# A change to a kernel

A Trainium2 kernel in Tile for eight cores. Each change is traced through the code before it is run; then its result is given, and at the end why.

## The inputs

From the reference program:

~~~python
kernel_name = 'mk_adaln_d1_jaxref_r8_b50e1b'
_drawn_inputs = setup_float32
def setup_float32(seed: int=0):
    np.random.seed(seed)
    _w = jnp.asarray
    def _L0_attn_setup():
        import jax, jax.numpy as jnp
        import numpy as np
        import math
        EPS_LN = 1e-05
        SCALE = 16.0
        def layer_norm(x, g):
            mean = jnp.mean(x, axis=-1, keepdims=True)
            var = jnp.var(x, axis=-1, keepdims=True)
            return (x - mean) * jax.lax.rsqrt(var + EPS_LN) * g
        def l2norm(t):
            n = jnp.linalg.norm(t, axis=-1, keepdims=True)
            return t / jnp.maximum(n, 1e-12)
        key = jax.random.key(0)
        ks = jax.random.split(key, 4)
        b, n, dim, h, dh = (4, 256, 128, 8, 64)
        inner = h * dh
        x = jax.random.normal(ks[0], (b, n, dim), dtype=jnp.float32)
        Wq = jax.random.normal(ks[1], (dim, inner), dtype=jnp.float32) * dim ** (-0.5)
        Wkv = jax.random.normal(ks[2], (dim, 2 * dh), dtype=jnp.float32) * dim ** (-0.5)
        Wout = jax.random.normal(ks[3], (inner, dim), dtype=jnp.float32) * inner ** (-0.5)
        norm_g = jnp.ones((dim,), dtype=jnp.float32)
        out_norm_g = jnp.ones((dim,), dtype=jnp.float32)
        return {'x': x, 'norm_g': norm_g, 'Wq': Wq, 'Wkv': Wkv, 'Wout': Wout, 'out_norm_g': out_norm_g}
    _L0_attn_in = _L0_attn_setup()
    def _L0_ffn_setup():
        import jax, jax.numpy as jnp
        import numpy as np
        B, T, D, E = (4, 128, 128, 8)
        HD = 4 * D
        key = jax.random.key(0)
        k1, k2, k3, k4 = jax.random.split(key, 4)
        std = 0.5 * D ** (-0.5)
        bound = 3.0 ** 0.5 * std
        x = jax.random.normal(k1, (B, T, D), dtype=jnp.float32)
        router_w = jax.random.normal(k2, (E, D), dtype=jnp.float32) * 0.02
        expert_fc = jax.random.uniform(k3, (E, D, HD), dtype=jnp.float32, minval=-bound, maxval=bound)
        expert_proj = jax.random.normal(k4, (E, D, HD), dtype=jnp.float32) * 0.02
        return {'x': x, 'router_w': router_w, 'expert_fc': expert_fc, 'expert_proj': expert_proj}
    _L0_ffn_in = _L0_ffn_setup()
    _L0_c = _w((lambda *s: np.random.randn(*s).astype(np.float32) * 0.05)(8, 128))
    _L0_wmod = _w((lambda *s: np.random.randn(*s).astype(np.float32) * 0.05)(128, 6 * 128) * 128 ** (-0.5))
    _d = {'L0_attn_x': _L0_attn_in['x'], 'L0_attn_norm_g': _L0_attn_in['norm_g'], 'L0_attn_Wq': _L0_attn_in['Wq'], 'L0_attn_Wkv': _L0_attn_in['Wkv'], 'L0_attn_Wout': _L0_attn_in['Wout'], 'L0_attn_out_norm_g': _L0_attn_in['out_norm_g'], 'L0_ffn_router_w': _L0_ffn_in['router_w'], 'L0_ffn_expert_fc': _L0_ffn_in['expert_fc'], 'L0_ffn_expert_proj': _L0_ffn_in['expert_proj'], 'L0_c': _L0_c, 'L0_wmod': _L0_wmod}
    _x0 = _d['L0_attn_x']
    _d['L0_attn_x'] = jax.random.normal(jax.random.fold_in(jax.random.key(0), 1), (8, 1024, 128), dtype=_x0.dtype)
    del _x0
    return _d
def setup_float32(seed=0):
    import zlib
    import numpy as np
    out = dict(_drawn_inputs(seed))
    spreads = {'L0_attn_norm_g': (1.0, 0.2), 'L0_attn_out_norm_g': (1.0, 0.2)}
    factors = {}
    for name, (base, spread) in spreads.items():
        noise = np.random.default_rng([zlib.crc32(name.encode()), seed]).standard_normal(out[name].shape)
        drawn = base * np.exp(spread * noise) if base else spread * noise
        out[name] = jnp.asarray(drawn.astype(out[name].dtype))
    for name, factor in factors.items():
        out[name] = (out[name] * factor).astype(out[name].dtype)
    return out
def setup_inputs():
    return {k: jnp.asarray(v).astype(jnp.bfloat16) for k, v in setup_float32(0).items()}
~~~

## The kernel

This version passes the check below. Parts that the changes do not touch are left out, as marked.

~~~python
import math
from collections import deque
from contextlib import ExitStack
import ml_dtypes
import numpy as np
from concourse import mybir
BF = mybir.dt.bfloat16
F32 = mybir.dt.float32
I16 = mybir.dt.int16
I32 = mybir.dt.int32
ACT = mybir.ActivationFunctionType
ALU = mybir.AluOpType
# ... lines 13 to 16 left out
NB = 4
CAP = 64
# ... lines 19 to 22 left out
def _consts():
    ident = np.eye(128, dtype=np.float32)
    upper = np.triu(np.ones((128, 128), np.float32))
    center = ident - 1.0 / 128.0
# ... lines 27 to 32 left out
    a = np.concatenate([ident, center, upper, sel, rev, part1, pad], axis=1)
    return a.astype(ml_dtypes.bfloat16)
class Handle:
    slot = None
# ... lines 37 to 51 stand in the diff
        self.ev[name] = Handle("dma", time)
    def place(self, task):
        op, prev = task[3], task[4]
        deps = ([prev] if prev is not None else []) if op.deps is None else op.deps
        deps = [self.ev.get(d) if isinstance(d, str) else d for d in deps]
        if None in deps:
            return None
        slot = 0.0
        if op.alloc:
            n, rel = self.pools[op.alloc]
            if len(rel) >= n:
                if rel[len(rel) - n] is None:
                    return None
# ... lines 65 to 70 stand in the diff
        return best
    def run(self):
        live = []
        while True:
            for task in self.tasks:
                task[3] = next(task[2], None)
                if task[3] is not None:
                    live.append(task)
            self.tasks = []
            if not live:
                return
            live.sort(key=lambda k: (k[0], k[1]))
# ... lines 83 to 96 stand in the diff
                rel.append(None)
            for f in op.free:
                p, i = (self.ev[f] if isinstance(f, str) else f).slot
                self.pools[p][1][i] = h.end
            if op.sig:
                self.ev[op.sig] = h
# ... lines 103 to 107 left out
def dv(n, ptr=0, mode=1):
    return 0.07 + n / (960.0 * mode) + 0.06 * ptr
def ac_(n, ap=0):
    return 0.07 + n / 1200.0 + 0.093 * ap
def pe(cols, mm=1, sw=0):
    return max(cols / 2000.0, 0.028 * mm) + 0.11 * sw
def po(n):
    return 0.1 + n * 0.002
def kernel(tc, ins, outs):
# ... lines 117 to 119 left out
    table = nc.inline_tensor(_consts(), name="ctab")
    itable = nc.inline_tensor(np.tile(np.arange(1, 513, dtype=np.int16), (128, 1)), name="itab")
    V, S, G, T = nc.vector, nc.scalar, nc.gpsimd, nc.tensor
# ... lines 123 to 133 stand in the diff
            return ps_m.tile(shape, dt, name="m", tag="m")
        ccol = const("ccol", [128, 1])
        nc.sync.dma_start(out=ccol[:], in_=c[:, :].rearrange("o d -> d o"))
# ... lines 137 to 141 left out
        cons = const("cons", [128, 396])
        nc.sync.dma_start(out=cons[:], in_=table[:, :])
        ident, center, upper = cons[:, 0:128], cons[:, 128:256], cons[:, 256:384]
        sel = cons[:, 384:386]
        rev = cons[:, 386:394]
        part1 = cons[:, 394:395]
        gcol = const("gcol", [128, 1])
        nc.sync.dma_start(out=gcol[:], in_=ins["L0_attn_norm_g"][:].rearrange("(d o) -> d o", o=1))
        w0 = const("w0", [128, 640])
# ... lines 151 to 158 left out
        wout = const("wout", [128, 4, 128])
# ... lines 160 to 173 left out
        es.enter_context(tc.manual_schedule(engines={ET.PE, ET.Activation, ET.DVE, ET.Pool}))
        S.preload_act_table_set("natural_log_exp_and_others")
        order.t["A"] = 1.5
# ... lines 177 to 180 left out
        ones = const("ones", [128, 128])
        G.memset(ones[:], 1.0)
        vA = const("vA", [128, 8, 65])
        G.memset(vA[:, :, 64:65], 1.0)
        def small(name, shape, dt=F32):
            return st.tile(shape, dt, name=name)
        def evac(dst, src, eng):
            if eng == "A":
# ... lines 189 to 199 stand in the diff
        dn = const("dn", [128, 8], F32)
        alph = const("alph", [128, 8], F32)
        rsall = const("rsall", [128, NB, 4, 4], F32)
        rkall = const("rkall", [128, 8])
        a2c, s2c = const("a2c", [128, 1], F32), const("s2c", [128, 1], F32)
        gag, gbf = const("gag", [128, 128]), const("gbf", [128, 128])
        woc = const("woc", [128, 4, 128])
        pjT = const("pjT", [128, 4, 8, 128])
        rT = const("rT", [128, 8])
        partf = const("partf", [128, 1], F32)
        def first_weights():
            cl = small("cl", [128, 1])
            yield Op("V", dv(1), ["ccol"])
# ... lines 213 to 216 left out
            yield Op("V", 0.35, sig="chi")
# ... lines 218 to 220 left out
            V.tensor_tensor(chi[:], cr[:], ccol[:], ALU.mult)
            V.scalar_tensor_tensor(clo[:], cr[:], ccol[:], chi[:], ALU.mult, ALU.subtract)
            h = yield Op("P", 0.15, ["chi", "wm1"], alloc="m")
            mcol = mt([128, 2])
# ... lines 225 to 227 left out
                T.matmul(mcol[:, i : i + 1], w, clo[:], start=False, stop=True)
            yield Op("V", 0.35, [h, "cons", "wm1"], free=[h], sig="silu")
            acol = small("acol", [128, 1])
# ... lines 231 to 280 stand in the diff
            tp = mt([128, 2, 128], BF)
            for i in range(2):
                T.transpose(tp[:, i, :], z[:, i, :], ident)
            yield Op("V", dv(256), free=[h], sig=f"zT{g}")
            V.tensor_copy(zT[:, f0 : f0 + 2, :], tp[:])
        def keys(g):
# ... lines 287 to 299 stand in the diff
            yield Op("V", dv(256) + dv(128) + 2 * dv(2), sig=f"dn{g}")
            V.tensor_reduce(ss[:], sq[:, :, 0:128], AX.X, ALU.add)
            V.tensor_reduce(kn[:], sq[:, :, 128:192], AX.X, ALU.add)
# ... lines 303 to 314 stand in the diff
                kr[:].unsqueeze(2).unsqueeze(3).broadcast_to([128, 2, 2, 64]),
                ALU.mult,
            )
            h = yield Op("P", pe(256, 2), [e2], alloc="m")
            tk = mt([128, 2, 128], BF)
            for i in range(2):
                T.transpose(tk[:, i, :], kh[:, i, :, :].rearrange("p a d -> p (a d)"), ident)
            if lead:
                yield Op("A", ac_(256), [h], free=[h], sig=f"kT{g}")
            else:
                yield Op("V", dv(256), [h], free=[h], sig=f"kT{g}")
            evac(kT[:, fs, :], tk[:], "A" if lead else "V")
        def vals(g, kv, kv_h):
            fs = slice(2 * g, 2 * g + 2)
            yield Op("A", 0.2, [f"dn{g}"])
            S.activation(alph[:, fs], dn[:, fs], ACT.Ln)
            S.activation(alph[:, fs], alph[:, fs], ACT.Exp, scale=-0.5)
            yield Op("V", dv(128), free=[kv_h], sig=f"vA{g}")
            V.tensor_tensor(
                vA[:, fs, 0:64], kv[:, :, 192:256], alph[:, fs].unsqueeze(2).broadcast_to([128, 2, 64]), ALU.mult
            )
        def queries(b, pairs, lead):
            np_ = len(pairs)
            p0 = pairs[0]
# ... lines 339 to 349 stand in the diff
            sq = const(f"sq{b % 2}{p0}", [128, np_, 256])
            if lead:
# ... lines 352 to 358 stand in the diff
                e = yield Op("G", po(256 * np_), [f])
                G.tensor_tensor(sq[:], q_s[:], q_s[:], ALU.mult)
            h = yield Op("P", pe(0, 2 * np_), [e], alloc="m")
            n2 = mt([128, 2, 2 * np_])
            for i in range(np_):
                for t in range(2):
                    T.matmul(n2[:, t, 2 * i : 2 * i + 2], sq[:, i, 128 * t : 128 * t + 128], sel, start=True, stop=True)
            nq = small(f"nq{b}{p0}", [128, 2, 2 * np_])
            yield Op("V", dv(4 * np_), [h, f"dn{b}"], free=[h])
            V.scalar_tensor_tensor(
                nq[:],
                dn[:, f0 : f0 + 2].unsqueeze(2).broadcast_to([128, 2, 2 * np_]),
# ... lines 371 to 387 stand in the diff
                order.ev[f"qT{b}{p}"] = order.ev[f"qT{b}{p0}"]
            V.tensor_tensor(
# ... lines 390 to 396 stand in the diff
                T.matmul(mp[:, 128 * i : 128 * i + 128], clo[:].broadcast_to([128, 128]), wmod[:, o : o + 128], start=False, stop=True)
            for i, o in enumerate((384, 512)):
                T.matmul(mp[:, 256 + i : 257 + i], wmod[:, o : o + 128], chi[:], start=True, stop=False)
                T.matmul(mp[:, 256 + i : 257 + i], wmod[:, o : o + 128], clo[:], start=False, stop=True)
            sg = const("sg", [128, 256], F32)
            mg = const("mg", [128, 256], F32)
            yield Op("V", 0.8)
            V.tensor_scalar(a2c[:], mp[:, 257:258], 1.0, None, ALU.add)
            V.tensor_copy(s2c[:], mp[:, 256:257])
            V.tensor_scalar(sg[:], mp[:, 0:256], 0.0, 2.0, ALU.is_ge, ALU.mult)
            yield Op("V", dv(256), free=[h])
            V.scalar_tensor_tensor(mg[:], sg[:], -1.0, mp[:, 0:256], ALU.add, ALU.mult)
            yield Op("V", 2 * dv(128) + dv(256))
            V.tensor_scalar(mg[:], mg[:], 0.25, None, ALU.max)
            V.scalar_tensor_tensor(gbf[:], sg[:, 128:256], -1.0, mg[:, 128:256], ALU.add, ALU.mult)
            V.scalar_tensor_tensor(mg[:, 0:128], sg[:, 0:128], -1.0, mg[:, 0:128], ALU.add, ALU.mult)
            yield Op("V", dv(128), ["og"], sig="gates")
# ... lines 414 to 429 stand in the diff
            V.tensor_copy(rT[:], rp[:])
            for cc in range(4):
                h = yield Op("P", pe(512, 4), ["wpj"], alloc="m")
                pp = mt([128, 8, 128], BF)
                for e in range(4):
                    T.transpose(pp[:, e, :], wpj0[:, e, 128 * cc : 128 * cc + 128], ident)
                yield Op("P", pe(512, 4))
                for e in range(4, 8):
                    T.transpose(pp[:, e, :], wpj0[:, e, 128 * cc : 128 * cc + 128], ident)
                for q in range(2):
                    yield Op("V", dv(512), [h, "gates"], free=[h] if q else (), sig=f"pj{cc}")
                    V.tensor_tensor(
                        pjT[:, cc, 4 * q : 4 * q + 4, :], pp[:, 4 * q : 4 * q + 4, :],
                        gbf[:].unsqueeze(1).broadcast_to([128, 4, 128]), ALU.mult,
                    )
        units = [(b, p, j) for b in range(NB) for p in range(4) for j in range(4)]
        lead_units = [(0, p, j) for j in range(4) for p in (0, 1)]
        seq = lead_units + [u for u in units if u not in lead_units]
        s_t, pts, o_t = {}, {}, {}
        ons = [const(f"on{b}", [128, 2, 512]) for b in range(NB)]
# ... lines 450 to 456 stand in the diff
                        rows = slice(64 * a, 64 * a + 64)
                        T.matmul(
                            s[:, a, 256 * jj : 256 * jj + 256], kT[rows, 2 * j + jj, :],
                            qT[rows, p, 256 * b : 256 * b + 256], start=True, stop=True,
                        )
        def exps():
            for u in seq:
                yield Op("A", 0.91, [f"s{u}"], alloc="pt", free=[f"s{u}"], sig=f"e{u}")
                pt = pts[u] = ptp.tile([128, 2, 512], BF, name="pt")
                S.activation(pt[:], s_t.pop(u)[:], ACT.Exp, scale=16.0)
        def values():
# ... lines 468 to 474 stand in the diff
                o, pt = o_t[b, p], pts.pop(u)
                for jj in range(2):
                    for a in range(2):
                        for t in range(2):
                            k = 2 * a + t
                            i0 = 256 * jj + 128 * t
                            T.matmul(
                                o[:, k, :], pt[:, a, i0 : i0 + 128], vA[:, 2 * j + jj, :],
                                start=(j == 0 and jj == 0 and k == 0), stop=(j == 3 and jj == 1),
                                skip_group_check=True,
                            )
        def normed():
            for b in range(NB):
                for p in range(4):
                    yield Op("V", 0.5, [f"pv{(b, p, 3)}"], free=[f"pv{(b, p, 0)}"], sig=f"on{b}{p}")
                    o = o_t.pop((b, p))
                    rs = rsall[:, b, p, :]
# ... lines 492 to 501 left out
        def pick(tail, n, aps=0, vp=0, mode=1):
            v = ("V", dv(n, vp, mode))
            return [v, ("A", ac_(n, aps))] if tail else [v]
        def out_t(b):
            tail = b == NB - 1
            pool, key = (ps_s, "s") if tail else (ps_m, "m")
            for p in range(4):
                h = yield Op("P", pe(256, 2), [f"on{b}{p}", f"post{b - 2}"] if b > 1 else [f"on{b}{p}"], alloc="m")
                tp = mt([128, 2, 128], BF)
                for t in range(2):
                    T.transpose(tp[:, t, :], ons[b][:, t, 128 * p : 128 * p + 128], ident)
                h = yield Op(pick(tail and p == 3, 256), 0, free=[h], sig=f"oT{b}{p}")
                evac(oTs[b % 2][:, p, :, :], tp[:], h.eng)
# ... lines 515 to 543 left out
                (V if h.eng == "V" else G).tensor_tensor(dst, rl[:], rl[:], ALU.mult)
        def scatter_t(b, eb, csb, pmT):
            h = yield Op("P", pe(512, 4), [f"sl{b}"], alloc="m")
            sr = mt([128, 2, 128])
            for t in range(2):
                T.matmul(sr[:, t, :], csb[:, t : t + 1].broadcast_to([128, 128]), ident, start=True, stop=False)
                T.matmul(sr[:, t, :], eb[:, t : t + 1].broadcast_to([128, 128]), ident, start=False, stop=True)
            dr = const(f"dr{b % 2}", [128, 256], I16)
            yield Op("V", dv(256, 1), free=[h])
            V.tensor_scalar(dr[:], sr[:].rearrange("k t d -> k (t d)"), partf[:], None, ALU.subtract)
            yield Op("V", 4 * dv(256, 0, 4), sig=f"pmT{b}")
            for s in range(4):
                V.tensor_scalar(pmT[:, s, :], dr[:], 128.0 * s, None, ALU.is_equal)
        def flags():
            lim = small("lim", [128, 64])
# ... lines 559 to 565 stand in the diff
            h = yield Op("P", 0.05, alloc="m")
            cnt = mt([128, 72])
            T.matmul(cnt[:], ones[:], ok[:], start=True, stop=True)
            bad = small("bad", [128, 72])
            yield Op("V", 0.3, free=[h], sig="flag")
# ... lines 571 to 574 left out
        def send(src, b):
            with tc.collective(replica_groups=[list(range(8))], shared_outs=[every[b][:]], sems=1) as cc:
                (recv,) = cc.sems
                cc.remote_dma_broadcast_einops(every[b][:], src, remote_sem=recv, repeat="R p f -> S p R f")
                cc.wait_inc(recv, 16, acquire=[every[b][:]])
            nc.sync.dma_start(
# ... lines 581 to 586 stand in the diff
            pool, key = (ps_s, "s") if tail else (ps_m, "m")
            oT = oTs[i2]
            def wt(name, shape, dt=BF):
                return const(f"{name}{i2}", shape, dt)
            def alloc(shape, dt=F32):
                return pool.tile(shape, dt, name=key, tag=key)
            deps = [f"oT{b}3", "woc"]
            if b > 1:
                deps.append(f"post{b - 2}")
            h = yield Op("P", pe(1024, 8), deps, alloc=key)
# ... lines 597 to 602 left out
            yield Op("V", 0.56)
            for t in range(2):
# ... lines 605 to 611 stand in the diff
            yield Op("V", 2 * dv(128, 1), deps=None if b else [h, "gates"], free=[h])
            for t in range(2):
                V.scalar_tensor_tensor(xg[:, t, :], op[:, t, :], r[:, t : t + 1], gag[:], ALU.mult, ALU.mult)
            yield Op("V", dv(256, 0, 2) + 0.56)
            V.tensor_tensor(x2[:], xg[:], x_sb[:, 2 * b : 2 * b + 2, :], ALU.add)
            mv2 = small(f"mv2{b}", [128, 2, 2])
            b62 = small(f"b62{b}", [128, 2, 6])
            for t in range(2):
# ... lines 620 to 626 stand in the diff
            for t in range(2):
                V.tensor_scalar(z2[:, t, :], x2[:, t, :], mv2[:, t, 0:1], r2[:, t : t + 1], ALU.subtract, ALU.mult)
            h = yield Op("P", pe(256, 2), alloc=key)
            hp = alloc([128, 2, 128], BF)
            for t in range(2):
                T.transpose(hp[:, t, :], z2[:, t, :], ident)
            h2T = wt("h2T", [128, 2, 128])
            h = yield Op(pick(tail, 256, 2, 2), 0, free=[h])
            if h.eng == "A":
                S.activation(h2T[:], hp[:], ACT.Identity, scale=a2c[:], bias=s2c[:])
            else:
                V.tensor_scalar(h2T[:], hp[:], a2c[:], s2c[:], ALU.mult, ALU.add)
            h = yield Op("P", 0.06, deps=None if b else [h, "rT"], alloc=key)
# ... lines 640 to 661 left out
            yield Op("V", 0.35, free=[h], sig=f"sl{b}")
            V.tensor_scalar(eb[:], m2[:], -float(CAP), 8.0 * CAP, ALU.mult, ALU.add)
            V.tensor_tensor(mc[:], cum[:], oh[:], ALU.mult)
# ... lines 665 to 668 left out
            order.add(prio_post + 0.5, scatter_t(b, eb, csb, pmT))
            if tail:
                order.add(prio_post + 0.6, flags())
            pm = wt("pm", [128, 2, 512])
# ... lines 673 to 714 stand in the diff
                for s in range(4):
                    T.matmul(fo[:, t, :], pmT[:, s, 128 * t : 128 * t + 128], ys[:, s, :], start=(s == 0), stop=(s == 3))
            y = ys_last if tail else wt("y", [128, 256])
            yield Op("V", dv(256), [h, "flag"] if tail else None, free=[h])
            V.tensor_tensor(
                y[:, 0:256], fo[:].rearrange("k t d -> k (t d)"), x2[:].rearrange("k t d -> k (t d)"), ALU.add
# ... lines 721 to 727 stand in the diff
        order.add(-1, queries(0, (0,), True))
        order.add(-0.5, queries(0, (1,), True))
        order.add(0, exps())
# ... lines 731 to 749 stand in the diff
        fi = const("fi", [1, 1], I32)
        V.tensor_scalar(fi[:], fl[:], 0.5, None, ALU.is_gt)
        flag = nc.values_load(fi[:], min_val=0, max_val=1)
        with tc.If(flag > 0):
            for b in range(NB):
                for t in range(2):
                    f = 2 * b + t
                    on = const("r_on", [128, 512])
                    for hd in range(8):
                        p, rows = hd // 2, slice(64 * (hd % 2), 64 * (hd % 2) + 64)
                        s = ps_s.tile([128, 2, 512], F32, name="s")
                        for i in range(2):
                            T.matmul(
                                s[:, i, :], qT[rows, p, 128 * f : 128 * f + 128],
                                kT[rows, 4 * i : 4 * i + 4, :].rearrange("d f t -> d (f t)"), start=True, stop=True,
# ... lines 765 to 767 left out
                        V.tensor_scalar(m[:], m[:], -16.0, None, ALU.mult)
                        pr = const("r_p", [128, 8, 128])
                        S.activation(
                            pr[:].rearrange("k f t -> k (f t)"), s[:].rearrange("k a t -> k (a t)"), ACT.Exp,
                            scale=16.0, bias=m[:],
# ... lines 773 to 781 left out
                        rs = small("r_rs", [128, 1])
# ... lines 783 to 804 left out
                    z2 = const("r_z2", [128, 128])
# ... lines 806 to 815 left out
                    V.tensor_tensor(eq[:], eq[:], rev, ALU.mult)
# ... lines 817 to 820 left out
                    for e in range(8):
                        hh = mt([128, 4, 128])
                        for cc in range(4):
                            T.matmul(hh[:, cc, :], wfc[:, e, 128 * cc : 128 * cc + 128], h2T[:], start=True, stop=True)
                        rl = const("r_rl", [128, 4, 128])
                        V.tensor_scalar(rl[:], hh[:], 0.0, None, ALU.max)
                        V.tensor_tensor(rl[:], rl[:], rl[:], ALU.mult)
                        yp = mt([128, 128])
                        for cc in range(4):
                            T.matmul(yp[:], rl[:, cc, :], pjT[:, cc, e, :], start=(cc == 0), stop=(cc == 3))
                        V.scalar_tensor_tensor(acc[:], yp[:], oh[:, e : e + 1], acc[:], ALU.mult, ALU.add)
                    y = const(f"r_y{b}", [128, 258 if b == NB - 1 else 256])
                    V.tensor_copy(y[:, 128 * t : 128 * t + 128], acc[:])
                if b == NB - 1:
                    V.memset(y[:, 256:258], 0.0)
                send(y[:], b)
~~~

## The check

Each version is built for the chip and then run in the instruction-level simulator with its race detector on. The run must end, and the outputs must be finite and agree with the reference within bounds. A version can fail by a data race, a semaphore race, a deadlock, NaN or inf, wrong values, a read of memory that it has not written, or a refusal by the build. The simulator fills memory that was never written with NaN and refuses most reads of bytes that still belong to an earlier tile. Tile gives a tile its slot at its first write; tiles of one tag take their slots in the order in which the code first writes them, while other ready work may be reordered; a deadlock over slots is found when the kernel is built. The race detector takes semaphore waits and drains, with what follows from them, as order. Queue order serves between TensorE's matmuls and transposes, except in the row-tile case below; on another engine it does not order a compute instruction's write after an earlier compute instruction's read, whatever the distance. It also counts as data races, when nothing orders them, two engines on one PSUM bank and 32-partition quadrant, reads included; two matmuls from different row tiles of one tiling mode into one bank and quadrant; and two Pool instructions in which different Q7 cores both read or both write the same 16 partitions, the cores being counted from each operand's start partition. A wait on an engine's compute instruction covers its earlier compute instructions. Most reads of SBUF or PSUM bytes last written under another tensor's name are refused, padding included.

## Change 1, to the kernel above

~~~diff
--- before.py
+++ after.py
@@ -37,15 +37,22 @@
     def __init__(self, eng, end):
         self.eng, self.end = eng, end
 class Op:
-    def __init__(self, eng, dur, deps=None, alloc=None, free=(), sig=None):
+    def __init__(self, eng, dur, deps=None, alloc=None, free=(), sig=None, mode="full"):
+        self.mode = mode
         self.alts = eng if isinstance(eng, list) else [(eng, dur)]
         self.deps, self.alloc, self.free, self.sig = deps, alloc, free, sig
+def rank(q):
+    prio, op = q[1][0], q[1][3]
+    if q[2] == "A" and q[3] < 0.6:
+        return min(prio, -0.2)
+    return min(prio, 1.5) if op.free else prio
 class Order:
     def __init__(self, pools):
         self.t = {"P": 0.0, "A": 0.0, "V": 0.0, "G": 0.0}
         self.pools = {k: (n, []) for k, n in pools.items()}
         self.ev = {}
         self.tasks = []
+        self.mode = "full"
     def add(self, prio, gen):
         self.tasks.append([prio, len(self.tasks), gen, None, None])
     def at(self, name, time):
@@ -65,6 +72,8 @@
                 slot = rel[len(rel) - n] + HOP
         best = None
         for eng, dur in op.alts:
+            if eng == "P" and op.mode != self.mode:
+                dur += 0.11
             s = max([slot, self.t[eng]] + [d.end + (0.0 if d.eng in (eng, "dma") else HOP) for d in deps])
             if best is None or s + dur < best[0] + best[3]:
                 best = (s, task, eng, dur)
@@ -83,14 +92,16 @@
             cands = [q for q in map(self.place, live) if q]
             assert cands, [(k[0], k[3].alts, k[3].deps, k[3].alloc) for k in live]
             best = min(cands, key=lambda q: q[0])
-            for q in cands:
-                if q[2] == best[2] and q[1][0] < best[1][0] and q[0] < best[0] + 0.6 * best[3]:
+            for q in sorted(cands, key=rank):
+                if q[2] == best[2] and rank(q) < rank(best) and q[0] < best[0] + min(0.25, 0.6 * best[3]):
                     best = q
                     break
             start, task, eng, dur = best
             op = task[3]
             h = Handle(eng, start + dur)
             self.t[eng] = h.end
+            if eng == "P":
+                self.mode = op.mode
             if op.alloc:
                 rel = self.pools[op.alloc][1]
                 h.slot = (op.alloc, len(rel))
@@ -123,11 +134,11 @@
     with ExitStack() as es:
         cp = es.enter_context(tc.sbuf_pool(name="const", bufs=1))
         st = es.enter_context(tc.sbuf_pool(name="stat", bufs=1))
-        ptp = es.enter_context(tc.sbuf_pool(name="pt", bufs=8))
+        ptp = es.enter_context(tc.sbuf_pool(name="pt", bufs=16))
         ps_s = es.enter_context(tc.psum_pool(name="ps_s", bufs=2))
         ps_o = es.enter_context(tc.psum_pool(name="ps_o", bufs=1))
         ps_m = es.enter_context(tc.psum_pool(name="ps_m", bufs=3))
-        order = Order({"s": 2, "o": 1, "m": 3, "pt": 8})
+        order = Order({"s": 2, "o": 1, "m": 3, "pt": 16})
         def const(name, shape, dt=BF):
             return cp.tile(shape, dt, name=name)
         def mt(shape, dt=F32):
@@ -189,11 +200,10 @@
                 S.activation(dst, src, ACT.Copy)
             else:
                 V.tensor_copy(dst, src)
+        scol, ucol = const("scol", [128, 1]), const("ucol", [128, 1])
         chi, clo = const("chi", [128, 1]), const("clo", [128, 1])
         acw = const("acw", [128, 768])
         bq = const("bq", [128, 4], F32)
-        brow = const("brow", [128, 256])
-        G.memset(brow[:], 0.0)
         zT = const("zT", [128, 8, 128])
         kT = const("kT", [128, 8, 128])
         qT = const("qT", [128, 4, 1024])
@@ -231,50 +241,50 @@
             V.tensor_scalar(acol[:], mcol[:, 1:2], 1.0, None, ALU.add)
             aC = const("aC", [128, 128])
             V.tensor_scalar(aC[:], center, acol[:], None, ALU.mult)
-            scol = const("scol", [128, 1])
             V.tensor_copy(scol[:], mcol[:, 0:1])
             h = yield Op("P", 0.2, alloc="m")
             K = mt([128, 132])
             T.matmul(K[:, 0:128], center, aC[:], start=True, stop=True)
             T.matmul(K[:, 128:129], center, scol[:], start=True, stop=True)
-            yield Op("V", 0.5, [h, "gcol"])
+            yield Op("V", 0.45, [h, "gcol"])
             gK = const("gK", [128, 128])
             V.tensor_scalar(gK[:], K[:, 0:128], gcol[:], None, ALU.mult)
-            ucol = const("ucol", [128, 1])
             V.tensor_scalar(ucol[:], K[:, 128:129], gcol[:], None, ALU.mult)
             e = yield Op("A", ac_(128), [h], free=[h])
             S.activation(acw[:, 512:640], K[:, 0:128], ACT.Copy)
-            h = yield Op("P", 0.9, ["wkv", "wq", e], alloc="s")
+            h2 = yield Op("P", 0.12, ["wkv", e], alloc="m")
+            wk_ = mt([128, 132])
+            T.matmul(wk_[:, 0:128], gK[:], w0[:, 512:640], start=True, stop=True)
+            h = yield Op("P", 0.6, ["wq"], alloc="s")
             wp = ps_s.tile([128, 2, 512], F32, name="s")
-            T.matmul(wp[:, 1, 0:128], gK[:], w0[:, 512:640], start=True, stop=True)
-            T.matmul(wp[:, 1, 128:256], scol[:].broadcast_to([128, 128]), center, start=True, stop=True)
-            T.matmul(wp[:, 1, 256:384], ucol[:].broadcast_to([128, 128]), w0[:, 512:640], start=True, stop=True)
+            for p in range(4):
+                T.matmul(wk_[:, 128 + p : 129 + p], w0[:, 128 * p : 128 * p + 128], ucol[:], start=True, stop=True)
             T.matmul(wp[:, 0, :], gK[:], w0[:, 0:512], start=True, stop=True)
-            for p in range(4):
-                T.matmul(wp[:, 1, 384 + p : 385 + p], w0[:, 128 * p : 128 * p + 128], ucol[:], start=True, stop=True)
-            yield Op("A", ac_(128), [h], sig="acw_kv")
-            S.activation(acw[:, 640:768], wp[:, 1, 0:128], ACT.Copy)
-            e = yield Op("V", dv(256), [h], sig="brow")
-            V.tensor_copy(brow[0:1, :], wp[0:1, 1, 128:384])
-            yield Op("V", dv(4), [h], sig="bq")
-            V.tensor_copy(bq[:], wp[:, 1, 384:388])
-            yield Op("A", ac_(512), [h], free=[h], sig="acw_q")
-            S.activation(acw[:, 0:512], wp[:, 0, :], ACT.Copy)
+            yield Op("A", ac_(128), [h2], sig="acw_kv")
+            S.activation(acw[:, 640:768], wk_[:, 0:128], ACT.Copy)
+            yield Op("V", dv(4), [h], free=[h2], sig="bq")
+            V.tensor_copy(bq[:], wk_[:, 128:132])
+            yield Op("V", dv(256), [h], sig="acw_q0")
+            V.tensor_copy(acw[:, 0:256], wp[:, 0, 0:256])
+            order.add(2, late_weights(h, wp))
+        def late_weights(h, wp):
+            yield Op("A", ac_(256), ["hksq0"], free=[h], sig="acw_q1")
+            S.activation(acw[:, 256:512], wp[:, 0, 256:512], ACT.Copy)
         def tokens(g):
             f0 = 2 * g
             mv = small(f"mv0_{g}", [128, 2, 2])
             b6 = small(f"b60_{g}", [128, 2, 6])
-            yield Op("V", 0.56, ["x0" if g == 0 else "x1"])
+            yield Op("V", 0.66, ["x0"] if g == 0 else ["x1", f"z{g - 1}"])
             for i in range(2):
                 V.bn_stats(b6[:, i, :], x_sb[:, f0 + i, :])
             for i in range(2):
                 V.bn_aggr(mv[:, i, :], b6[:, i, :])
             r = small(f"r0_{g}", [128, 2])
-            yield Op("A", 0.3)
+            yield Op("A", 0.43)
             S.activation(r[:], mv[:, :, 1], ACT.Ln, bias=epst[:])
             S.activation(r[:], r[:], ACT.Exp, scale=-0.5)
             z = const(f"z{g}", [128, 2, 128])
-            yield Op("V", 2 * dv(128, 2, 4))
+            yield Op("V", 2 * dv(128, 2, 4), sig=f"z{g}")
             for i in range(2):
                 V.tensor_scalar(z[:, i, :], x_sb[:, f0 + i, :], mv[:, i, 0:1], r[:, i : i + 1], ALU.subtract, ALU.mult)
             h = yield Op("P", pe(256, 2), alloc="m")
@@ -287,13 +297,15 @@
             f0 = 2 * g
             fs = slice(f0, f0 + 2)
             lead = g == 0
-            kv_h = yield Op("P", pe(1024, 4), ["acw_kv", "brow", f"zT{g}"], alloc="m")
-            kv = mt([128, 2, 256])
+            kv_h = yield Op("P", pe(1024, 4), ["acw_kv", f"zT{g}"], alloc="s" if lead else "m")
+            kv = ps_s.tile([128, 2, 256], F32, name="s") if lead else mt([128, 2, 256])
             for i in range(2):
-                T.matmul(kv[:, i, :], zT[:, f0 + i, :], acw[:, 512:768], start=True, stop=False)
-                T.matmul(kv[:, i, :], ones[:], brow[:], start=False, stop=True)
+                T.matmul(kv[:, i, 0:128], zT[:, f0 + i, :], acw[:, 512:640], start=True, stop=False)
+                T.matmul(kv[:, i, 0:128], scol[:].broadcast_to([128, 128]), center, start=False, stop=True)
+                T.matmul(kv[:, i, 128:256], zT[:, f0 + i, :], acw[:, 640:768], start=True, stop=False)
+                T.matmul(kv[:, i, 128:256], ucol[:].broadcast_to([128, 128]), w0[:, 512:640], start=False, stop=True)
             sq = const(f"hksq{g}", [128, 2, 192])
-            yield Op("A", ac_(384))
+            yield Op("A", ac_(384), sig=f"hksq{g}")
             S.activation(sq[:], kv[:, :, 0:192], ACT.Square)
             ss = small(f"ss{g}", [128, 2])
             kn = small(f"kn{g}", [128, 2])
@@ -303,12 +315,12 @@
             V.tensor_scalar(dn[:, fs], ss[:], 1.0 / 128.0, EPS, ALU.mult, ALU.add)
             V.scalar_tensor_tensor(kn[:], dn[:, fs], 1e-24, kn[:], ALU.mult, ALU.max)
             kr = small(f"kr{g}", [128, 2])
-            e = yield Op("A", 0.3)
+            e = yield Op("A", 0.43)
             S.activation(kr[:], kn[:], ACT.Ln, scale=2.0**20)
             S.activation(kr[:], kr[:], ACT.Exp, scale=-0.5, bias=k10[:])
             kh = const(f"kh{g}", [128, 2, 2, 64])
             e2 = yield Op("V", dv(256), [e], sig=f"kh{g}")
-            order.add(0.5 if lead else 3, vals(g, kv, kv_h))
+            order.add(2.6, vals(g, kv, kv_h))
             V.tensor_tensor(
                 kh[:],
                 kv[:, :, 128:192].unsqueeze(2).broadcast_to([128, 2, 2, 64]),
@@ -339,11 +351,12 @@
             f0 = 2 * b
             cols = slice(256 * b, 256 * b + 256)
             zt = zT[:, f0 : f0 + 2, :].rearrange("p f t -> p (f t)")
-            deps = ["acw_q", f"zT{b}"]
+            deps = [f"acw_q{p0 // 2}", f"zT{b}"]
             if b:
                 deps.append("qT02" if b == 1 else f"qT{b - 1}{p0}")
-            h = yield Op("P", pe(256 * np_, np_), deps, alloc="m")
-            qp = mt([128, np_, 256])
+            po_ = p0 == 0 and lead
+            h = yield Op("P", pe(256 * np_, np_), deps, alloc="o" if po_ else "m")
+            qp = ps_o.tile([128, np_, 256], F32, name="o") if po_ else mt([128, np_, 256])
             for i, p in enumerate(pairs):
                 T.matmul(qp[:, i, :], acw[:, 128 * p : 128 * p + 128], zt, start=True, stop=True)
             q_s = const(f"q_s{b % 2}{p0}", [128, np_, 256])
@@ -352,7 +365,7 @@
                 e = yield Op("A", np_ * ac_(256, 1), [h, "bq"])
                 for i, p in enumerate(pairs):
                     S.activation(sq[:, i, :], qp[:, i, :], ACT.Square, bias=bq[:, p : p + 1])
-            f = yield Op("V", np_ * dv(256, 1), [h, "bq"], free=[h])
+            f = yield Op("V", np_ * dv(256, 1), [h, e, "bq"] if lead else [h, "bq"], free=[h])
             for i, p in enumerate(pairs):
                 V.tensor_scalar(q_s[:, i, :], qp[:, i, :], bq[:, p : p + 1], None, ALU.add)
             if not lead:
@@ -371,17 +384,29 @@
                 1e-24 / 256.0, n2[:], ALU.mult, ALU.max,
             )
             rq = small(f"rq{b}{p0}", [128, 2, 2 * np_], BF)
-            yield Op("A", 0.3)
+            yield Op("A", 0.43)
             S.activation(nq[:], nq[:], ACT.Ln, scale=2.0**20)
             S.activation(rq[:], nq[:], ACT.Exp, scale=-0.5, bias=k10[:])
-            h = yield Op("P", pe(256 * np_, 4 * np_, 2), alloc="m")
+            if not lead:
+                rqx = const(f"rqx{b % 2}{p0}", [128, 4 * np_, 64])
+                yield Op("G", po(128 * np_))
+                G.tensor_copy(
+                    rqx[:], rq[:].rearrange("k t a -> k (t a)").unsqueeze(2).broadcast_to([128, 4 * np_, 64])
+                )
+            h = yield Op("P", pe(256 * np_, 2 * np_), alloc="m", mode="col" if lead else "full")
             rb = mt([128, np_, 2, 128])
             for i in range(np_):
                 for t in range(2):
-                    for a in range(2):
+                    if lead:
+                        for a in range(2):
+                            T.matmul(
+                                rb[64 * a : 64 * a + 64, i, t, :],
+                                rq[:, t, 2 * i + a : 2 * i + a + 1].broadcast_to([128, 64]), ident, start=True, stop=True,
+                            )
+                    else:
+                        k = 2 * np_ * t + 2 * i
                         T.matmul(
-                            rb[64 * a : 64 * a + 64, i, t, :], rq[:, t, 2 * i + a : 2 * i + a + 1].broadcast_to([128, 64]), ident,
-                            start=True, stop=True,
+                            rb[:, i, t, :], rqx[:, k : k + 2, :].rearrange("k a d -> k (a d)"), ident, start=True, stop=True
                         )
             yield Op("V", dv(256 * np_), free=[h], sig=f"qT{b}{p0}")
             for p in pairs:
@@ -390,7 +415,7 @@
                 qT[:, p0 : p0 + np_, cols], q_s[:], rb[:].rearrange("k p t d -> k p (t d)"), ALU.mult
             )
         def mod_rows():
-            h = yield Op("P", pe(512, 8), ["silu", "wm2"], alloc="m")
+            h = yield Op("P", pe(512, 8), ["silu", "wm2", "qT01"], alloc="m")
             mp = mt([128, 260])
             for i, o in enumerate((256, 640)):
                 T.matmul(mp[:, 128 * i : 128 * i + 128], chi[:].broadcast_to([128, 128]), wmod[:, o : o + 128], start=True, stop=False)
@@ -414,16 +439,16 @@
             V.tensor_tensor(gag[:], mg[:, 0:128], og[:], ALU.mult)
         def prep_out():
             ws = small("ws", [128, 4])
-            yield Op("V", dv(512), ["wout"])
+            yield Op("V", dv(512), ["wout", "qT01"])
             V.tensor_reduce(ws[:], wout[:], AX.X, ALU.add)
             yield Op("V", dv(4))
             V.tensor_scalar(ws[:], ws[:], 1.0 / 128.0, None, ALU.mult)
             yield Op("G", po(512), sig="woc")
             G.tensor_tensor(woc[:], wout[:], ws[:].unsqueeze(2).broadcast_to([128, 4, 128]), ALU.subtract)
         def prep_experts():
-            yield Op("V", dv(1), ["cons"])
+            yield Op("V", dv(1), ["qT01"])
             V.tensor_copy(partf[:], part1)
-            h = yield Op("P", 0.05, ["rw"], alloc="m")
+            h = yield Op("P", 0.05, alloc="m")
             rp = mt([128, 8], BF)
             T.transpose(rp[:], rw0[:], ident[0:8, 0:8])
             yield Op("V", dv(8), free=[h], sig="rT")
@@ -450,7 +475,7 @@
         def scores():
             for u in seq:
                 b, p, j = u
-                yield Op("P", pe(512, 4, 1), [f"kT{j}", f"qT{b}{p}"], alloc="s", sig=f"s{u}")
+                yield Op("P", pe(512, 4), [f"kT{j}", f"qT{b}{p}"], alloc="s", sig=f"s{u}", mode="row")
                 s = s_t[u] = ps_s.tile([128, 2, 512], F32, name="s")
                 for jj in range(2):
                     for a in range(2):
@@ -468,7 +493,7 @@
             for u in units:
                 b, p, j = u
                 yield Op(
-                    "P", pe(520, 8, 1), [f"e{u}", f"vA{j}"], alloc="o" if j == 0 else None, free=[f"e{u}"], sig=f"pv{u}"
+                    "P", pe(520, 8), [f"e{u}", f"vA{j}"], alloc="o" if j == 0 else None, free=[f"e{u}"], sig=f"pv{u}"
                 )
                 if j == 0:
                     o_t[b, p] = ps_o.tile([128, 4, 65], F32, name="o")
@@ -559,7 +584,7 @@
             ok = small("ok", [128, 72], BF)
             rs = rsall[:].rearrange("k b p i -> k (b p i)")
             yield Op("V", 0.3, [f"on{NB - 1}3"])
-            V.tensor_scalar(lim[:], rs, 1e-30, None, ALU.is_ge)
+            V.tensor_scalar(lim[:], rs, 1e-4, None, ALU.is_ge)
             V.scalar_tensor_tensor(ok[:, 0:64], rs, 1e20, lim[:], ALU.is_le, ALU.mult)
             yield Op("V", 0.1, [f"sl{NB - 1}"])
             V.tensor_scalar(ok[:, 64:72], rkall[:], float(CAP), None, ALU.is_le)
@@ -581,6 +606,11 @@
                 out=out[:, :, :].rearrange("r (p f) d -> p r f d", f=8)[:, :, 2 * b : 2 * b + 2, :],
                 in_=every[b][:, :, 0:256].rearrange("p r (f d) -> p r f d", f=2),
             )
+        def evac_y(b, base, n, yp, ys, h, y0, tail):
+            h = yield Op(pick(tail, 128 * n), 0, [h], free=[y0], sig=f"ys{b}{base // 2}")
+            if n == 4:
+                order.ev[f"ys{b}1"] = h
+            evac(ys[:, base : base + n, :], yp[:], h.eng)
         def post(b):
             tail = b == NB - 1
             i2 = b % 2
@@ -605,7 +635,7 @@
                 V.bn_stats(b6[:, t, :], op[:, t, :])
             for t in range(2):
                 V.bn_aggr(mv[:, t, :], b6[:, t, :])
-            yield Op("A", 0.3)
+            yield Op("A", 0.43)
             r = ln_scale(mv, f"r1{b}")
             xg = wt("xg", [128, 2, 128])
             x2 = wt("x2", [128, 2, 128])
@@ -620,7 +650,7 @@
                 V.bn_stats(b62[:, t, :], x2[:, t, :])
             for t in range(2):
                 V.bn_aggr(mv2[:, t, :], b62[:, t, :])
-            yield Op("A", 0.3)
+            yield Op("A", 0.43)
             r2 = ln_scale(mv2, f"r2{b}")
             z2 = wt("z2", [128, 2, 128])
             yield Op("V", 2 * dv(128, 2, 4))
@@ -673,42 +703,45 @@
             yield Op("V", 2 * dv(512, 1, 4))
             for t in range(2):
                 V.tensor_scalar(pm[:, t, :], iota[:], sl[:, t : t + 1], None, ALU.is_equal)
-            h = yield Op("P", pe(1024, 2), alloc=key)
-            xp = alloc([128, 512])
-            for t in range(2):
-                T.matmul(xp[:], z2[:, t, :], pm[:, t, :], start=(t == 0), stop=(t == 1))
             xs = wt("xs", [128, 512])
-            g0 = h
-            for q in range(2):
-                qs = slice(256 * q, 256 * q + 256)
-                h = yield Op(pick(tail, 256, 2, 2), 0, [g0], free=[g0] if q else (), sig=f"xs{b}{q}")
+            parts = []
+            for qs in (slice(0, 256), slice(256, 512)) if tail else (slice(0, 512),):
+                h = yield Op("P", pe(2 * (qs.stop - qs.start), 2), alloc=key)
+                xp = alloc([128, qs.stop - qs.start])
+                for t in range(2):
+                    T.matmul(xp[:], z2[:, t, :], pm[:, t, qs], start=(t == 0), stop=(t == 1))
+                parts.append((qs, h, xp))
+            for q, (qs, h, xp) in enumerate(parts):
+                h = yield Op(pick(tail, qs.stop - qs.start, 2, 2), 0, [h], free=[h], sig=f"xs{b}{q}")
+                if not tail:
+                    order.ev[f"xs{b}1"] = h
                 if h.eng == "A":
-                    S.activation(xs[:, qs], xp[:, qs], ACT.Identity, scale=a2c[:], bias=s2c[:])
+                    S.activation(xs[:, qs], xp[:], ACT.Identity, scale=a2c[:], bias=s2c[:])
                 else:
-                    V.tensor_scalar(xs[:, qs], xp[:, qs], a2c[:], s2c[:], ALU.mult, ALU.add)
+                    V.tensor_scalar(xs[:, qs], xp[:], a2c[:], s2c[:], ALU.mult, ALU.add)
             r2s = wt("r2s", [128, 8, 4, CAP])
             for s in range(4):
                 order.add(prio_post + 0.1 * s, ffn(b, s, xs, r2s, pool, key, tail))
             ys = wt("ys", [128, 4, 128])
-            okey, opool = ("o", ps_o) if tail else (key, pool)
-            first = True
             for s in range(4):
                 deps = [f"sq{b}{s}", "pj3"] if tail else [f"sq{b}{k}" for k in range(4)] + ["pj3"]
-                h = yield Op("P", pe(512, 8, 1), deps, alloc=okey if first else None)
-                if first:
-                    y0 = h
-                    yp = opool.tile([128, 4, 128], F32, name=okey, tag=okey)
-                    first = False
+                if s % 2 == 0 and (tail or s == 0):
+                    okey, opool = ("o", ps_o) if tail and s else ("m", ps_m)
+                    h = y0 = yield Op("P", pe(512, 8), deps, alloc=okey, mode="col")
+                    yp = opool.tile([128, 2 if tail else 4, 128], F32, name=okey, tag=okey)
+                    base = s
+                else:
+                    h = yield Op("P", pe(512, 8), deps, mode="col")
                 for cc in range(4):
                     for i in range(2):
                         e = 2 * s + i
                         T.matmul(
-                            yp[CAP * i : CAP * i + CAP, s, :], r2s[:, e, cc, :], pjT[:, cc, e, :],
+                            yp[CAP * i : CAP * i + CAP, s - base, :], r2s[:, e, cc, :], pjT[:, cc, e, :],
                             start=(cc == 0), stop=(cc == 3),
                         )
-            for q in range(2):
-                h2 = yield Op(pick(tail, 256), 0, [h], free=[y0] if q else (), sig=f"ys{b}{q}")
-                evac(ys[:, 2 * q : 2 * q + 2, :], yp[:, 2 * q : 2 * q + 2, :], h2.eng)
+                if s == 3 or (tail and s == 1):
+                    n = s + 1 - base
+                    order.add(prio_post, evac_y(b, base, n, yp, ys, h, y0, tail))
             h = yield Op("P", pe(1024, 8), [f"ys{b}0", f"ys{b}1", f"pmT{b}"], alloc=key)
             fo = alloc([128, 2, 128])
             for t in range(2):
@@ -721,7 +754,7 @@
             )
             yield Op("G", 0.6, sig=f"post{b}")
             send(y[:], b)
-        prio_post = 6
+        prio_post = 0.5
         order.add(-2, first_weights())
         order.add(-1, tokens(0))
         order.add(-1, keys(0))
@@ -731,19 +764,19 @@
         order.add(1, scores())
         order.add(2, normed())
         for g in range(1, 4):
-            order.add(-0.4 + 0.1 * g, tokens(g))
-            order.add(-0.4 + 0.1 * g, keys(g))
+            order.add(2.1 + 0.1 * g, tokens(g))
+            order.add(2.1 + 0.1 * g, keys(g))
         order.add(3, queries(0, (2, 3), False))
-        order.add(4, values())
+        order.add(2.05, values())
         for b in range(1, NB):
-            order.add(5, queries(b, (0, 1), False))
-            order.add(5, queries(b, (2, 3), False))
+            order.add(0.8, queries(b, (0, 1), False))
+            order.add(0.8, queries(b, (2, 3), False))
         for b in range(NB):
-            order.add(prio_post - 1 + b * 0.01, out_t(b))
+            order.add(prio_post + b * 0.01, out_t(b))
             order.add(prio_post + b * 0.01, post(b))
-        order.add(8, mod_rows())
-        order.add(8, prep_out())
-        order.add(8, prep_experts())
+        order.add(3, mod_rows())
+        order.add(3.1, prep_out())
+        order.add(3.2, prep_experts())
         order.run()
         fl = const("fl", [1, 1], F32)
         V.tensor_reduce(fl[:], every[NB - 1][0:1, :, 256], AX.X, ALU.max)
~~~

### Trace

**Step 1. Hunks in order.**
- `Op`, `rank`, `Order`: a `mode` field, an array-switch cost of 0.11, and a new choice among candidates. These alter emission order and the engine that `place` picks among `op.alts`.
- Pools: `pt` 8 to 16, in both the Tile pool and the `Order` count.
- Constants: `brow` goes; `scol`, `ucol` move up.
- `first_weights`: new `m` tile `wk_` [128,132]; `wp` keeps bank 0 only; `acw_q` splits into `acw_q0` and `acw_q1`, the latter in `late_weights`.
- `tokens`: dependency on `z{g-1}`.
- `keys`: `kv` of group 0 in tag `s`; the bias comes by two accumulating matmuls. `vals` priority becomes 2.6.
- `queries`: first `qp` in tag `o`; `rqx` filled by Pool; full-width matmuls when not lead.
- `mod_rows`, `prep_out`, `prep_experts`: dependencies on `qT01`.
- `scores`, `values`: mode and duration numbers.
- `flags`: limit 1e-4.
- `evac_y`, `post`: `xp` in parts, `yp` in one or two tiles, evacuation as its own task.
- Priorities.

**Step 2. Can the emission order break a slot?** `place` returns None while `rel[len(rel) - n] is None`, so a tile is emitted only after the tile n places before it has had its `free` op emitted. A slot deadlock in the tags `s`, `o`, `m` and `pt` therefore needs a `free` that precedes a later access of that tile. Each changed `free` must be checked as the last access. `rank` only sorts candidates that `place` accepts; `sorted(cands, key=rank)` compares numbers. Events still gate emission.

**Step 3. `wk_` and `wp`.** `wk_[:, 0:128]` is written in the op of `h2`. Columns 128 to 131 are written in the op of `h`, each with `start=True, stop=True`. The Trainium skill's page on PSUM says that `first_mm` clears bits over the bank, not data, and nothing accumulates here later, so columns 0:128 survive. ScalarE then reads 0:128, and VectorE reads 128:132 with `free=[h2]`. That is the last access. VectorE reads `wp[:, 0, 0:256]`, and afterwards `order.add(2, late_weights(h, wp))` makes the task whose read of 256:512 carries `free=[h]`. Two engines read one bank in both tiles; Tile serialises a same-bank pair of two engines within a tensor. Bank 1 of `wp` is never written, and no printed line reads it.

**Step 4. Could `late_weights` wait for ever?** It needs `hksq0`, which needs `kv` of group 0 in tag `s`. That tag has two slots: `wp` is tile 0, `kv` is tile 1. Neither needs a third. Score tile 2 needs `wp` freed, which follows `hksq0`; score tile 3 needs `kv` freed by `vals(0)`, whose dependencies are `dn0` and its own ops. No cycle.

**Step 5. Are the keys' numbers kept?** Formerly row 0 of `brow` held `scol`ᵀ·center and `ucol`ᵀ·w0[512:640], added through ones. Now `scol[:].broadcast_to([128, 128])` against `center` puts the same row on every token in columns 0:128, and `ucol` against `w0[:, 512:640]` does so in 128:256. Within the bank the order for i=0 is: start 0:128, add, start 128:256, add; then i=1 likewise. Each start clears the bits of finished groups only, so no partial sum is lost. `scol` and `ucol` are written by VectorE before `acw_kv` is emitted. The tile is 2×256×4 = 2048 bytes, one bank. Its last read is in `vals`, with `free=[kv_h]`; `kh` is emitted in the same step that queues `vals`, so before it.

**Step 6. Three `m` slots and three `kv` tiles.** Groups 1 to 3 could hold all of tag `m`. Between the `kv` allocation and `vals` the ops are on ScalarE and VectorE, without an allocation. `tk` may wait while `vals` frees. It resolves.

**Step 7. `queries`.** For pairs (0), (1) and (0,1) `p0 // 2` is 0 and the columns lie in 0:256; for (2,3) it is 1 and they lie in 256:512. The signals match what was written. The `o` tile `qp` [128,1,256] is 1024 bytes; its `free` sits on the VectorE op, with ScalarE's square emitted earlier. `values` allocates `o` only after an exponential that needs `qT00`.

**Step 8. `rqx`.** With np_=2: shape [128,8,64]; source index t·4 + 2i + a. For t=0, i=0, k=0; for t=1, i=1, k = 4+2 = 6, so rows 0:64 take `rq[:,1,2]` and rows 64:128 take `rq[:,1,3]`, as the column-tiled form did. Pool reads and writes SBUF only, from partition 0. The name `rqx{b % 2}{p0}` returns two batches later, behind `qT{b-1}{p0}`, itself behind the earlier batch, so its matmuls are already emitted. The copy rewrites the whole tile.

**Step 9. Space.** Growth: 8×2048 for `pt`, four `rqx` of 1024, less 512 for `brow`, about 20 KiB. The total cannot be formed, because allocations are left out; the large printed ones (`pjT` 8 KiB, `qT` 8 KiB, `ons` 8 KiB, `pt` 32 KiB, `r2s` 8 KiB) sum far below the roughly 208 KiB usable.

**Step 10. `xp`.** Non-tail: one part of 512 columns, one evacuation; `xs{b}1` is aliased to its handle. Tail: two [128,256] tiles take both `s` slots, then each is evacuated and freed. Nothing between them allocates `s` in this task, and `ffn` tasks are added afterwards. `xp[:]` and `xs[:, qs]` agree in width.

**Step 11. `yp`.** Non-tail: allocated at s=0, base 0, evacuated after s=3 with n=4 by one op; `ys{b}0` and `ys{b}1` both point to it. Tail: s=0,1 in `m`, evacuated to `ys[:, 0:2]` with signal `ys30`; s=2,3 in `o`, base 2, to `ys[:, 2:4]` with `ys31`. `y0` is rebound before the second `evac_y`, which gets it as an argument. The final matmul lists both signals. Halves i=0 and i=1 interleave their groups, but lie in different quadrants, whose bits the PSUM page calls independent. The `o` slot was freed by `normed`. The tail's `m` tile waits for `sq31`, produced in tag `s`, so no hold on `m` blocks it.

**Step 12. Events that only batch 0 lists.** `post(b)` for b>0 does not list `gates` or `rT`. Could `post(1)` read `gag` first? `oT13` needs sixteen units of batch 1 after batch 0, tens of microseconds at 0.91 each, whereas `mod_rows` is ready after `qT01` and moves up from 8 to 3. No cycle of priority holds it that long, though the schedule itself cannot be computed from the print. `pj3` is signalled at q=0 already; the q=1 op can start at that end, before a TensorE reader, which adds `HOP`.

**Step 13. `flags`.** If `rsall` holds row sums, the least legal sum is 1024·e⁻¹⁶ = 1.15e-4, above 1e-4. The writing lines are left out. Were it tripped, the recomputing branch still sends an answer, so the values would stand.

**Step 14. Weighing.** No certain fault was met. The riskiest new access is the second half of `wp`, read late by ScalarE; `yield Op("A", ac_(256), ["hksq0"], free=[h], sig="acw_q1")` closes it, since the slot is released only there. Remaining doubt lies in emission order under the new priorities and in the omitted lines. The forecast is a pass.

Verdict before the run: it passes the check (chance of passing: 80 in 100).

### Result

The version read memory that it had not written, or went out of bounds.

~~~text
concourse.bass_interp.WorkerFailure: Worker process crashed during simulation: 3 (exit code 1)
Worker 3 raised RuntimeError: Attempt to read data for sbuf tensor r_y0_3345 (id: 427) accessed memory that's potentially conflicting with
- r_y0_2938 (line 143, id: 374)
~~~

## Trying a fix

Worker 3 read r_y0_3345 over bytes last written under r_y0_2938, both from line 143, `const`. In the `flag > 0` arm, r_y0 is made inside the `t` loop: t=0 writes columns 0:128 of one tile, t=1 writes 128:256 of the next, and `send(y[:], b)` reads both halves. All r_y tiles share this old slip. The arm now runs because `flags` uses 1e-4 for 1e-30. `rsall` likely holds reciprocals of exponential sums; 1024·e^16 is about 9.1e9, so a legal value can be 1.1e-10, and any sum above 1e4 trips the bound. Step 13 assumed sums. A repair needs a bound below legal values and one tile for both halves. Mending only the tile would leave ordinary rows tripping the flag.

~~~diff
--- before.py
+++ after.py
@@ -585,5 +585,5 @@
             rs = rsall[:].rearrange("k b p i -> k (b p i)")
             yield Op("V", 0.3, [f"on{NB - 1}3"])
-            V.tensor_scalar(lim[:], rs, 1e-4, None, ALU.is_ge)
+            V.tensor_scalar(lim[:], rs, 1e-30, None, ALU.is_ge)
             V.scalar_tensor_tensor(ok[:, 0:64], rs, 1e20, lim[:], ALU.is_le, ALU.mult)
             yield Op("V", 0.1, [f"sl{NB - 1}"])
@@ -786,4 +786,5 @@
         with tc.If(flag > 0):
             for b in range(NB):
+                r_y = const(f"r_y{b}", [128, 258 if b == NB - 1 else 256])
                 for t in range(2):
                     f = 2 * b + t
@@ -863,7 +864,6 @@
                             T.matmul(yp[:], rl[:, cc, :], pjT[:, cc, e, :], start=(cc == 0), stop=(cc == 3))
                         V.scalar_tensor_tensor(acc[:], yp[:], oh[:, e : e + 1], acc[:], ALU.mult, ALU.add)
-                    y = const(f"r_y{b}", [128, 258 if b == NB - 1 else 256])
-                    V.tensor_copy(y[:, 128 * t : 128 * t + 128], acc[:])
+                    V.tensor_copy(r_y[:, 128 * t : 128 * t + 128], acc[:])
                 if b == NB - 1:
-                    V.memset(y[:, 256:258], 0.0)
-                send(y[:], b)
+                    V.memset(r_y[:, 256:258], 0.0)
+                send(r_y[:], b)
~~~

The old bound keeps ordinary rows out of the recomputing arm, and that arm now fills one r_y tile per batch before sending it. Each tag still has one slot of the same size, so space does not grow. What could remain is a fault of the main path that the crash hid: wrong values or a race under the new emission order. If `rsall` is not a reciprocal, something else raised the flag. The reciprocal reading fits well, so a pass is likely. Chance of passing: 86 in 100.

The patched version passed the check.

The pass shows that the patched version as a whole meets the check; neither hunk was run alone, and it was not run on a chip. One `r_y` tile per batch cures the fault. The bound 1e-30 rests on a guess at left-out lines and gives up the change's stricter limit. "A repair needs a bound below legal values" is false: a sound arm may run on ordinary rows. With the old bound the arm likely stayed unrun, so its mending is argued, not shown.

## Why change 1 failed

The deciding rule is the check's own: most reads of SBUF or PSUM bytes last written under another tensor's name are refused, this one among them. Before the change, `flag > 0` being false kept the arm from running. The stricter limit most likely made the arm live. No printed run changes it alone, and the lines that write `rsall` are left out.

On a chip only the checker probably objects: if both tiles get the same single slot of `const`, as the overlap suggests, the first half's bytes are still there (not run).

The trace in hindsight. Step 13 went wrong: "Were it tripped, the recomputing branch still sends an answer, so the values would stand." The branch was taken as sound without being run by hand, although its deciding lines are printed: two trips of `t` call `const(f"r_y{b}", ...)` twice, and `send(y[:], b)` follows the loop.

The same step also reasoned only from "If `rsall` holds row sums". Its 1.15e-4 is right for sums, but the other reading, reciprocals, was not weighed. There the limit 1e-4 lies among ordinary values, and the branch becomes live. Which reading holds is not printed, and the pass of the patched version does not settle it.

Step 14 repeated the omission by naming the late read of `wp` as the riskiest access.

To carry over. When a change moves the threshold that guards a fallback branch, trace the branch as if it were taken. When a loop creates a new tile on each trip and the last one is read after the loop, for most reads every byte read must have been written under that last tile before the read.
